# A change to a kernel

A Trainium2 kernel in raw Bass for eight cores. Each change is traced through the code before it is run; then its result is given, and at the end why.

## The inputs

From the reference program:

~~~python
kernel_name = 'mk_prb_d1_jaxref_1024_7a6278'
def setup_inputs(seed: int = 0):
    np.random.seed(seed)
    _w = jnp.asarray
    def _L0_attn_setup():
        import jax, jax.numpy as jnp
        import numpy as np
        LN_EPS = 1e-05
        key = jax.random.key(seed)
        ks = jax.random.split(key, 6)
        B, L, H, N = (4, 4096, 1024, 64)
        x = jax.random.normal(ks[0], (B, L, H), dtype=jnp.float32)
        gamma = jnp.ones((H,), dtype=jnp.float32)
        beta = jnp.zeros((H,), dtype=jnp.float32)
        LR = jax.random.normal(ks[1], (N,), dtype=jnp.float32)
        LI = jax.random.normal(ks[2], (N,), dtype=jnp.float32)
        CR = jax.random.normal(ks[3], (H, N), dtype=jnp.float32)
        CI = jax.random.normal(ks[4], (H, N), dtype=jnp.float32)
        D = jax.random.normal(ks[5], (H,), dtype=jnp.float32)
        return {'x': x, 'gamma': gamma, 'beta': beta, 'LR': LR, 'LI': LI, 'CR': CR, 'CI': CI, 'D': D}
    _L0_attn_in = _L0_attn_setup()
    def _L0_ffn_setup():
        import jax, jax.numpy as jnp
        import numpy as np
        B, S, H = (4, 2048, 1024)
        F = 4096
        E = 8
        JITTER_EPS = 0.01
        def _sparse_mixer_top2(scores, jitter_eps):
            vals, idx = jax.lax.top_k(scores, 2)
            neg_inf = -jnp.inf
            m1 = vals[:, :1]
            factor1 = jnp.maximum(jnp.abs(scores), m1)
            mask1 = (m1 - scores) / factor1 > 2 * jitter_eps
            p1 = jax.nn.softmax(jnp.where(mask1, neg_inf, scores), axis=-1)
            mult1 = jnp.take_along_axis(p1, idx[:, :1], axis=-1)[:, 0]
            m2 = vals[:, 1:2]
            factor2 = jnp.maximum(jnp.abs(scores), m2)
            mask2 = (m2 - scores) / factor2 > 2 * jitter_eps
            top1_onehot = jnp.arange(scores.shape[-1])[None, :] == idx[:, :1]
            s2 = jnp.where(top1_onehot, neg_inf, scores)
            p2 = jax.nn.softmax(jnp.where(mask2, neg_inf, s2), axis=-1)
            mult2 = jnp.take_along_axis(p2, idx[:, 1:2], axis=-1)[:, 0]
            return (mult1, mult2, idx)
        key = jax.random.key(seed)
        k0, k1, k2, k3, k4 = jax.random.split(key, 5)
        hidden_states = jax.random.normal(k0, (B, S, H), dtype=jnp.float32)
        gate_w = jax.random.normal(k1, (E, H), dtype=jnp.float32) * 0.02
        w1 = jax.random.normal(k2, (E, F, H), dtype=jnp.float32) * 0.02
        w2 = jax.random.normal(k3, (E, H, F), dtype=jnp.float32) * 0.02
        w3 = jax.random.normal(k4, (E, F, H), dtype=jnp.float32) * 0.02
        return {'hidden_states': hidden_states, 'gate_w': gate_w, 'w1': w1, 'w2': w2, 'w3': w3}
    _L0_ffn_in = _L0_ffn_setup()
    _d = {
        "L0_attn_x": _L0_attn_in["x"],
        "L0_attn_gamma": _L0_attn_in["gamma"],
        "L0_attn_beta": _L0_attn_in["beta"],
        "L0_attn_LR": _L0_attn_in["LR"],
        "L0_attn_LI": _L0_attn_in["LI"],
        "L0_attn_CR": _L0_attn_in["CR"],
        "L0_attn_CI": _L0_attn_in["CI"],
        "L0_attn_D": _L0_attn_in["D"],
        "L0_ffn_gate_w": _L0_ffn_in["gate_w"],
        "L0_ffn_w1": _L0_ffn_in["w1"],
        "L0_ffn_w2": _L0_ffn_in["w2"],
        "L0_ffn_w3": _L0_ffn_in["w3"],
    }
    _x0 = _d["L0_attn_x"]
    _d["L0_attn_x"] = jax.random.normal(jax.random.fold_in(jax.random.key(seed), 1), (1, 16384, 1024), dtype=_x0.dtype)
    del _x0
    return _d
~~~

## The kernel

This version passes the check below. Parts that the changes do not touch are left out, as marked.

~~~python
import math
import numpy as np
import concourse.bass as bass
import concourse.mybir as mybir
from concourse.bass_utils import run_bass_kernel_spmd
F32 = mybir.dt.float32
BF16 = mybir.dt.bfloat16
I32 = mybir.dt.int32
AF = mybir.ActivationFunctionType
OP = mybir.AluOpType
H = 1024
L = 16384
NCORE = 8
LC = L // NCORE
T = 128
NOWN = LC // T
NPRE = (L - LC) // T
# ... lines 18 to 29 stand in the diff
NF = F // 128
NBLK = 24
NSLOT = 40
EPS = 1e-5
JIT2 = 0.02
TWO_PI = float(np.float32(2.0 * math.pi))
TWO_PI_ERR = float(np.float64(TWO_PI) - 2.0 * math.pi)
# ... lines 37 to 43 stand in the diff
    for s in range(E * NSLOT):
        places += [s] * (1 if s % NSLOT < NF else DOWN_STEPS)
    steps, pe, act, ev = {}, {}, {}, {}
    at = 0
    pair_pe = []
    def put(name, n, least):
        nonlocal at
        while places[at] < least:
            at += 1
        steps.setdefault(places[at], []).append((name, n))
        at += 1
        return places[at - 1]
# ... lines 56 to 61 stand in the diff
        return last_group
    for p in range(NPAIR):
        for k in range(4):
# ... lines 65 to 72 stand in the diff
            done += 2
        pe.setdefault(here, []).append(("pair", p))
        pair_pe.append(here)
    group(groups)
    for h in range(2):
        put("affine", h, 0)
    for h in range(2):
        last = put("u", (0, h), 0)
    slot = last + 1
    y_slot = []
    for i in range(2 * NOWN + 1):
# ... lines 84 to 91 left out
        for name in ("prod_a", "prod_b", "prod_s"):
            last = put(name, i, slot + 1)
        if j + 1 < NOWN:
            put("state", i, 0)
            last = put("u", (j + 1, h), 0)
        slot = last if last % NSLOT >= NF else last + 1
    pool = {}
    for j in range(NOWN):
# ... lines 100 to 106 stand in the diff
            where, ready = (q, i), q * NSLOT + 2 * (i - 9) + 2
            if i >= NBLK:
                where, ready = (q + 1, i - NBLK), e
        pool.setdefault(where, []).append(j)
        assert j + 2 >= NOWN or ready + 2 <= y_slot[2 * (j + 2)], (j, ready, y_slot[2 * (j + 2)])
    assert slot < E * NSLOT
    return steps, pe, act, pool
def build_program():
    nc = bass.Bass("TRN2", target_bir_lowering=False)
    d_x = nc.dram_tensor("x_shift", [L, H], F32, kind="ExternalInput").ap()
    d_mask = nc.dram_tensor("mask_pre", [128, NPRE], F32, kind="ExternalInput").ap()
    d_gw = nc.dram_tensor("gate_wT", [H, E], F32, kind="ExternalInput").ap()
    d_w13 = nc.dram_tensor("w13", [E, 16, 128, 4096], F32, kind="ExternalInput").ap()
    d_w2 = nc.dram_tensor("w2", [E, 8, 128, 4096], F32, kind="ExternalInput").ap()
    d_cr = nc.dram_tensor("CR", [H, NST], F32, kind="ExternalInput").ap()
    d_ci = nc.dram_tensor("CI", [H, NST], F32, kind="ExternalInput").ap()
    d_gamma = nc.dram_tensor("gamma", [H], F32, kind="ExternalInput").ap()
    d_beta = nc.dram_tensor("beta", [H], F32, kind="ExternalInput").ap()
    d_D = nc.dram_tensor("Dvec", [H], F32, kind="ExternalInput").ap()
    d_lr = nc.dram_tensor("LR", [NST], F32, kind="ExternalInput").ap()
# ... lines 127 to 133 stand in the diff
    HTF = A("HTF", [128, 16 * CAP], F32)
# ... lines 135 to 141 stand in the diff
    SLOTI = A("SLOTI", [128, 2 * NOWN], I32)
    PASSI = A("PASSI", [128, 64], I32)
    XROW = A("XROW", [128, NX * 48], I32)
    LISTB = A("LISTB", [128, (E + NX) * NTT * 2], F32)
    ATAB = A("ATAB", [128, GRP * 128], BF16)
    FT = A("FT", [128, 8 * 128], BF16)
    TT = A("TT", [128, 3 * H], BF16)
    CC = A("CC", [128, 2 * H], BF16)
    GBB = A("GBB", [128, 2 * H], F32)
    SSB = A("SSB", [128, 3 * 512], F32)
    OWNS = A("OWNS", [128, 64], F32)
    PST = A("PST", [128, 64], F32)
    LAM = A("LAM", [128, 64], F32)
    MASKB = A("MASKB", [128, NPRE], BF16)
    KI32 = A("KI32", [128, 1], I32)
    WRK = A("WRK", [128, 4608], F32)
    RING = [RINGF[:, i * 2048:(i + 1) * 2048].bitcast(BF16) for i in range(8)]
    HT = HTF[:, :].bitcast(BF16)
# ... lines 160 to 166 stand in the diff
    C1, C2 = CC[:, 0:H], CC[:, H:2 * H]
    GB, BB = GBB[:, 0:H], GBB[:, H:2 * H]
    SB = [SSB[:, i * 512:(i + 1) * 512] for i in range(3)]
    R1, NB1, R2 = (OWNS[:, i * 16:(i + 1) * 16] for i in range(3))
    WB = WRK[:, :].bitcast(BF16)
    XP = [GB, BB, WRK[:, 0:H], WRK[:, H:2 * H]]
    NB = [WB[:, 4096 + i * H:4096 + (i + 1) * H] for i in range(4)]
    NR = [WB[:, i * H:(i + 1) * H] for i in range(2)]
    UB = [WB[:, 2048 + i * H:2048 + (i + 1) * H] for i in range(2)]
    PR = [WB[:, 4096 + i * 512:4096 + (i + 1) * 512] for i in range(4)]
    PQ = [WB[:, 6144 + i * 512:6144 + (i + 1) * 512] for i in range(2)]
    YT = [ATAB[:, :].bitcast(F32), WRK[:, 3584:4608]]
    RP = GBB[:, :]
    KF = GBB[:, 0:H]
    PTMP = WRK[:, 0:H]
# ... lines 182 to 188 stand in the diff
    GATEF = WRK[:, 4544:4608]
    ONEHOT, BEFORE, ONES = (ROUTEB[:, i * 128:(i + 1) * 128] for i in range(3))
    RSC = [RINGF[:, 7 * 2048 + i * 128:7 * 2048 + (i + 1) * 128] for i in range(16)]
    GATEC = RSC[10][:, 0:64]
# ... lines 193 to 199 left out
    PS = [nc.alloc_psum_tensor(f"PSF{i}", [128, 512], F32) for i in range(8)]
    PBT = PS[7][:, :].bitcast(BF16)
# ... lines 202 to 244 left out
        v.reduce_sum(per_tile(3), r3(RSC[4]), axis=mybir.AxisListType.X)
        v.reduce_max(per_tile(1), r3(RSC[8]), axis=mybir.AxisListType.X)
# ... lines 247 to 260 left out
        v.reduce_sum(per_tile(6), r3(RSC[4]), axis=mybir.AxisListType.X)
# ... lines 262 to 293 left out
            v.tensor_copy(SLOTI[:, k * NOWN:(k + 1) * NOWN], RSM[:, (8 + k) * 16:(9 + k) * 16])
        return v.drain()
    def o3(a):
        return a.rearrange("p (g o) -> p g o", o=1)
# ... lines 298 to 304 stand in the diff
        return v.drain()
    def pass_extra(v):
        n = RSM[:, 160:168]
        x = RSM[:, 168:176]
        tmp = RSM[:, 176:184]
        v.tensor_scalar(x, n, float(CAP), None, OP.is_gt)
        for i in range(NX):
            v.memset(RSC[9][:, i:i + 1], float(i))
# ... lines 313 to 321 left out
        cum, alt = RSC[0][:, 0:E], RSC[0][:, E:2 * E]
        v.tensor_copy(cum, x)
        v.drain()
        for step in (1, 2, 4):
# ... lines 326 to 328 left out
            cum, alt = alt, cum
        past, here = RSC[1][:, 0:NX * E], RSC[2][:, 0:NX * E]
# ... lines 331 to 338 left out
        en, xn_, nn = RSC[3][:, 0:NX], RSC[3][:, 8:8 + NX], RSC[3][:, 16:16 + NX]
        v.reduce_sum(o3(en), p3, axis=mybir.AxisListType.X)
# ... lines 341 to 345 left out
        v.reduce_sum(o3(nn), h3, axis=mybir.AxisListType.X)
        v.tensor_scalar(en, en, float(E - 1), None, OP.min)
        v.drain()
        start, off = RSC[3][:, 24:24 + NX], RSC[3][:, 32:32 + NX]
        v.tensor_tensor(start, order, xn_, OP.subtract)
        v.drain()
        v.tensor_scalar(start, start, float(CAP), float(CAP), OP.mult, OP.add)
        v.drain()
        v.tensor_sub(nn, nn, start)
# ... lines 355 to 369 stand in the diff
        v.tensor_tensor(rows, o3(en).broadcast_to([128, NX, 48]), per_pass(RSC[9][:, 16:64]), OP.mult)
        v.drain()
        v.tensor_tensor(rows, rows, per_pass(RSC[5][:, 0:48]), OP.add)
        v.drain()
        v.tensor_copy(XROW[:, :].rearrange("p (g c) -> p g c", c=48), rows)
        return v.drain()
    def inv_sqrt(v, y, val, bits, half, tmp, rounds):
        v.tensor_scalar(bits, val.bitcast(I32), 1, None, OP.arith_shift_right)
# ... lines 378 to 404 left out
    def double(v, tab, lo, hi, m, k):
        src, dst = tab[:, lo:lo + m], tab[:, hi:hi + m]
# ... lines 407 to 445 left out
    def advance(v, h, k, add):
        src, dst = SB[cur[h]], SB[cur[2]]
# ... lines 448 to 453 left out
    SEM_NAMES = (
# ... lines 455 to 460 left out
        "pre_in_0", "pre_in_1", "pre_in_2", "pre_in_3", "pre_st", "pre_x", "pre_mm", "grp", "gb_in",
        "nr_0", "nr_1", "u_rdy", "fwd_mm", "prod", "st_ev", "inv_mm", "y_ev", "y_add_0", "y_add_1",
        "base_out", "list_in", "row_0", "row_1", "row_2", "row_3", "row_4", "xt_tr", "xt_ev",
        "ring_0", "ring_1", "ring_2", "ring_3", "ring_4", "ring_5", "ring_6", "ring_7",
        "gu_mm", "silu", "gmul", "dn_mm", "dn_ev", "tail_mm", "tail_ev", "added",
        "adds_settled", "adds_done") + tuple("tail_%d" % q for q in range(E + NX)) \
        + tuple("list_%d" % q for q in range(E, E + NX)) + tuple("own_x_%d" % j for j in range(NOWN)) \
        + tuple("xn_st_%d" % j for j in range(NTT))
# ... lines 469 to 480 stand in the diff
        own = E * NBLK // 8
        n = b // 8 + 1
        return 16 * (n if n <= own else 2 * n - own)
    def ring_sem(b):
        return sm["ring_%d" % (b % 8)]
    def entry(eng, reg, col):
        eng.reg_load(reg, PASSI[0:1, col:col + 1])
# ... lines 488 to 494 stand in the diff
        for h in range(2):
            sp.dma_start(out=LAM[64 * h:64 * h + 64, 8:9], in_=d_lr.rearrange("(p one) -> p one", one=1),
                         allow_slow_non_contiguous=True).then_inc(sm["lam_in"], 16)
            sp.dma_start(out=LAM[64 * h:64 * h + 64, 9:10], in_=d_li.rearrange("(p one) -> p one", one=1),
                         allow_slow_non_contiguous=True).then_inc(sm["lam_in"], 16)
        sp.dma_start(out=GATEF.rearrange("p (hc e) -> p hc e", e=E),
                     in_=d_gw.rearrange("(hc p) e -> p hc e", p=128),
                     allow_slow_non_contiguous=True).then_inc(sm["gate_in"], 16)
        for j in range(NOWN):
            sp.dma_start(out=XOWN[j], in_=d_x[(NPRE + j) * T:(NPRE + j + 1) * T, :]).then_inc(sm["own_x_%d" % j], 16)
        c3 = CSTG.rearrange("p (hc n) -> p hc n", n=2 * NST)
        sp.dma_start(out=c3[:, :, 0:NST], in_=d_cr.rearrange("(hc p) n -> p hc n", p=128)).then_inc(sm["c_in"], 16)
        sp.dma_start(out=c3[:, :, NST:2 * NST],
                     in_=d_ci.rearrange("(hc p) n -> p hc n", p=128)).then_inc(sm["c_in"], 16)
        sp.dma_start(out=DROW, in_=d_D.unsqueeze(0)).then_inc(sm["c_in"], 16)
        sp.wait_ge(sm["empty_ids"], 1)
        sp.wait_ge(sm["empty_w"], 1)
        sp.dma_start(out=d_list.rearrange("(c s) w -> c (s w)", s=CAP), in_=EMPTY).then_inc(sm["empty_stored"], 16)
        for j in range(NOWN):
            sp.wait_ge(sm["own_x_%d" % j], 16)
            sp.dma_start(out=d_out[j * T:(j + 1) * T, :], in_=XOWN[j]).then_inc(sm["base_out"], 16)
        for j in range(NOWN):
            sp.wait_ge(sm["own_n"], j + 1)
# ... lines 518 to 527 stand in the diff
        for q in range(E):
            load_list(q, q * LSTR)
        sp.wait_ge(sm["tables"], 1)
        for c in range(NPRE):
            if c >= 4:
                sp.wait_ge(sm["pre_x"], c - 3)
            sp.dma_start(out=XP[c % 4], in_=d_x[c * T:(c + 1) * T, :]).then_inc(sm["pre_in_%d" % (c % 4)], 16)
        sp.wait_ge(sm["pre_x"], NPRE)
        sp.dma_start(out=GB, in_=d_gamma.unsqueeze(0).partition_broadcast(128)).then_inc(sm["gb_in"], 16)
        sp.dma_start(out=BB, in_=d_beta.unsqueeze(0).partition_broadcast(128)).then_inc(sm["gb_in"], 16)
        for j in range(NOWN):
            if j >= 2:
                sp.wait_ge(sm["u_rdy"], 2 * (j - 1))
            sp.dma_start(out=NR[j % 2], in_=d_xn[j * T:(j + 1) * T, :]).then_inc(sm["nr_%d" % (j % 2)], 16)
        sp.wait_ge(sm["extra_tab"], 1)
# ... lines 543 to 546 left out
        sp.wait_ge(sm["adds_done"], 1)
        sp.wait_ge(sm["base_out"], 16 * NOWN)
        for b in range(2):
            sp.wait_ge(sm["y_add_%d" % b], 16 * NOWN // 2)
        sp.wait_ge(sm["added"], 64 * E)
        sp.wait_ge(sm["adds_settled"], E)
    def gpsimd_prog(g):
# ... lines 554 to 564 left out
        for k in range(2):
            g.iota(ids[:, :, k, 0:1], [[T, NOWN], [1, 1]], base=0, channel_multiplier=1).then_inc(sm["token_ids"], 1)
# ... lines 567 to 569 left out
        g.iota(EMPTY.bitcast(I32).rearrange("p (a w) -> p a w", w=2)[:, :, 0:1],
               [[1, CAP], [0, 1]], base=LC, channel_multiplier=0).then_inc(sm["empty_ids"], 1)
        wide = g.alloc_register("wide")
        nx = g.alloc_register("extra_passes")
        def load_block(q, i, e):
            b = q * NBLK + i
            was, wi = (b - 8) // NBLK, (b - 8) % NBLK
# ... lines 577 to 583 stand in the diff
                return
            table = (d_w13 if i < 16 else d_w2).rearrange("e i p (h c) -> (e i p h) c", h=2)
            for h in range(2):
                c = (q - E) * 2 * NBLK + 2 * i + h
                g.indirect_dma_start(
                    out=RING[b % 8][:, h * 2048:(h + 1) * 2048], out_offset=None, in_=table,
                    in_offset=bass.IndirectOffsetOnAxis(ap=XROW[:, c:c + 1], axis=0)).then_inc(ring_sem(b), 16)
        def gather_rows(q):
            g.wait_ge(list_sem(q), 16 * E if q < E else 16)
# ... lines 593 to 610 stand in the diff
                add_tile(q, 4, sm["tail_%d" % q])
        def settle_adds(q):
            g.wait_ge(sm["added"], 64 * (q + 1))
            with g.If_ne(entry(g, wide, 28 + q), 0):
                g.wait_ge(sm["tail_%d" % q], 16)
            g.sem_inc(sm["adds_settled"], 1)
        own_added = [0]
        def add_ready(q, i):
            for j in POOL_STEPS.get((q, i), ()):
                g.wait_ge(sm["y_ev"], 2 * (j + 1))
                g.dma_start(out=d_out[j * T:(j + 1) * T, :], in_=YT[j % 2],
                            accum_op=OP.add).then_inc(sm["y_add_%d" % (j % 2)], 16)
                own_added[0] += 1
# ... lines 624 to 632 left out
        for k in range(2):
            for j in range(NOWN):
                g.indirect_dma_start(
                    out=d_list[:, :], out_offset=bass.IndirectOffsetOnAxis(
                        ap=SLOTI[:, k * NOWN + j:k * NOWN + j + 1], axis=0),
                    in_=ENTRY[:, j * 4 + k * 2:j * 4 + k * 2 + 2], in_offset=None).then_inc(sm["scattered"], 16)
        for b in range(NTT):
            g.wait_ge(sm["xn_st_%d" % b], 16 * len(range(b, NOWN, NTT)))
        g.wait_ge(sm["pad_stored"], 16 * NTT)
# ... lines 642 to 644 left out
        for q in range(E):
            for i in range(NBLK):
                add_ready(q, i)
# ... lines 648 to 652 left out
                    settle_own()
                    add_rows(q - 1)
                if i == 7 and q + 1 < E:
# ... lines 656 to 663 stand in the diff
        def extra(g, i):
            gather_rows(E + i)
            for b in range(NBLK):
# ... lines 667 to 671 left out
    def scalar_prog(s):
        s.wait_ge(sm["angles"], 1)
        s.activation(FAF, FP, AF.Sin, bias=NPI, scale=TWO_PI / 256.0)
        s.activation(FBF, LK, AF.Sin, bias=NPI, scale=TWO_PI / 256.0).then_inc(sm["waves"], 1)
# ... lines 676 to 683 left out
        s.activation(IA, FAF, AF.Identity, scale=WCOL)
# ... lines 685 to 687 left out
        s.activation(IAN, IA, AF.Identity, scale=-1.0)
# ... lines 689 to 691 left out
        def normal(j):
            s.wait_ge(sm["own_st"], j // 8 + 1)
            if j >= NTT:
                s.wait_ge(sm["xn_st_%d" % (j % NTT)], 16 * (j // NTT))
            s.activation(ROWS[j % NTT], XOWN[j], AF.Identity, bias=NB1[:, j:j + 1],
                         scale=R1[:, j:j + 1]).then_inc(sm["own_n"], 1)
        for j in range(NOWN):
            for h in range(2):
# ... lines 700 to 703 left out
                s.activation(XTF[n % 4], PS[n % 4][:, :], AF.Identity).then_inc(sm["xtv"], 1)
# ... lines 705 to 708 left out
        for k in range(4):
            s.wait_ge(sm["pow_tr"], k + 1)
            s.activation(ATAB[:, k * 512:(k + 1) * 512], PS[k][:, :], AF.Identity).then_inc(sm["pow_ev"], 1)
        s.activation(A1T, PS[3][:, 384:512], AF.Identity).then_inc(sm["pow_ev"], 1)
# ... lines 713 to 716 left out
        for h in range(2):
            hs = slice(h * 512, (h + 1) * 512)
            s.wait_ge(sm["resp_mm"], h + 1)
            s.activation(T1[:, hs], PS[h][:, :], AF.Identity)
            s.activation(T4[:, hs], PS[h][:, :], AF.Identity)
            s.activation(T2[:, hs], PS[2 + h][:, :], AF.Identity)
            s.drain()
            s.activation(T4[0:1, hs], PS[2 + h][0:1, :], AF.Identity)
# ... lines 725 to 742 stand in the diff
                    if j >= 2:
# ... lines 744 to 755 stand in the diff
                    s.wait_ge(sm["gu_mm"], u + 1)
# ... lines 757 to 781 stand in the diff
            experts(s, E + i)
        in_order(s, nx, extra)
    def tensor_prog(t):
# ... lines 785 to 791 left out
        def score(n):
            t.wait_ge(sm["xtv"], n + 1)
            j = n // 2
            for k in range(4):
                hc = 4 * (n % 2) + k
                mm = t.matmul(PS[7][:, j * 8:(j + 1) * 8], XTF[n % 4][:, k * 128:(k + 1) * 128],
                              GATEC[:, hc * E:(hc + 1) * E], start=(hc == 0), stop=(hc == 7), skip_group_check=True)
            mm.then_inc(sm["sc_mm"], 1)
        for n in range(2 * NOWN):
# ... lines 801 to 804 left out
            for k in range(4):
                hc = 4 * h + k
# ... lines 807 to 812 left out
        for hc in range(8):
# ... lines 814 to 826 left out
        t.matmul(PS[7][:, 256:384], ONES, ONEHOT, start=True, stop=True,
                 skip_group_check=True).then_inc(sm["rank_mm"], 1)
# ... lines 829 to 831 left out
        for i in range(GRP):
            mm = t.matmul(PS[6][:, 256:256 + NGRP], ATAB[:, i * 128:(i + 1) * 128], masks[:, i, :],
                          start=(i == 0), stop=(i == GRP - 1), skip_group_check=True)
        mm.then_inc(sm["gm_mm"], 1)
        t.wait_ge(sm["lags"], 1)
        t.wait_ge(sm["cs_ev"], 1)
        for h in range(2):
            mm = t.matmul(PS[4 + h][:, :], LK, C1F[:, h * 512:(h + 1) * 512], start=True, stop=True)
        mm.then_inc(sm["taps_mm"], 1)
# ... lines 841 to 847 left out
        wide = t.alloc_register("wide")
        rows = t.alloc_register("rows")
        flips = [0]
        halves = [0]
        def flip_rows(t, q, k):
            n = q * NTT + k
            t.wait_ge(sm["row_%d" % k], 16 * (q + 1))
            if n > 0:
                t.wait_ge(sm["xt_ev"], n)
# ... lines 857 to 859 left out
        def inverse(i, flipped):
# ... lines 861 to 863 left out
            t.wait_ge(sm["xt_ev"], flipped)
# ... lines 865 to 869 left out
            t.matmul(PS[7][:, :], IB, PR[3], start=False, stop=True,
                     skip_group_check=True).then_inc(sm["inv_mm"], 1)
        def forward(i):
# ... lines 873 to 878 left out
            mm = t.matmul(PS[5][:, :], FB, u, start=True, stop=True, skip_group_check=True)
            if j + 1 < NOWN:
                mm = t.matmul(PS[6][:, :], A1T, u, start=True, stop=True, skip_group_check=True)
            mm.then_inc(sm["fwd_mm"], 1)
        def prefix_pair(p):
            for c in (2 * p, 2 * p + 1):
                g, i = c // GRP, c % GRP
                t.wait_ge(sm["pre_x"], c + 1)
# ... lines 887 to 889 left out
                for h in range(2):
                    mm = t.matmul(PS[4 + h][:, :], a, NB[c % 4][:, h * 512:(h + 1) * 512], start=(i == 0),
                                  stop=(i == GRP - 1), skip_group_check=True)
            mm.then_inc(sm["pre_mm"], 1)
        def between(slot, flipped):
            for step, n in PE_STEPS.get(slot, ()):
                if step == "pair":
                    prefix_pair(n)
                if step == "half":
                    if n > 0:
                        inverse(n - 1, flipped)
                    if n < 2 * NOWN:
                        forward(n)
# ... lines 903 to 928 stand in the diff
                    if done > 0:
                        t.wait_ge(sm["y_ev"], done)
                    flip_rows(t, q + 1, (f - 16) // 2)
                if q + 1 < E and f >= 16:
# ... lines 933 to 982 stand in the diff
            flip_rows(t, 0, k)
        t.wait_ge(sm["resp_ev"], 2)
        t.wait_ge(sm["gm_ev"], 1)
        for q in range(E):
            experts(t, q)
        def extra(t, i):
            t.wait_ge(sm["y_ev"], 2 * NOWN)
            for k in range(NTT):
# ... lines 991 to 993 left out
    def vector_prog(v):
# ... lines 995 to 1001 left out
        v.sem_inc(sm["empty_w"], 1)
# ... lines 1003 to 1073 left out
        for j in range(NOWN):
            v.wait_ge(sm["own_x_%d" % j], 16)
            at = (j % 16) * 12
# ... lines 1077 to 1129 left out
        v.tensor_copy(PST[:, 48:48 + NGRP], PS[6][:, 256:256 + NGRP]).then_inc(sm["gm_ev"], 1)
# ... lines 1131 to 1136 left out
        v.tensor_add(KF[0:1], KF[0:1], DROW)
        v.drain().then_inc(sm["taps"], 1)
        pass_extra(v).then_inc(sm["extra_tab"], 1)
        v.wait_ge(sm["resp_ev"], 2)
# ... lines 1141 to 1148 stand in the diff
                    w = 1 if step == "stat1" else 0
                    c = 2 * n + w
                    v.wait_ge(sm["pre_in_%d" % (c % 4)], 16 * (c // 4 + 1))
                    v.bn_stats(PST[:, 12 * w:12 * w + 6], XP[c % 4][:, 0:512])
                    v.bn_stats(PST[:, 12 * w + 6:12 * w + 12], XP[c % 4][:, 512:1024])
                    v.drain()
                if step == "stat2":
                    for w in range(2):
                        v.bn_aggr(PST[:, 24 + 2 * w:26 + 2 * w], PST[:, 12 * w:12 * w + 12])
# ... lines 1158 to 1163 left out
                if step == "stat3":
# ... lines 1165 to 1168 left out
                    if n >= 2:
                        v.wait_ge(sm["pre_x"], 2 * n - 2)
# ... lines 1171 to 1173 left out
                    v.drain().then_inc(sm["pre_st"], 1)
                if step == "group":
                    g, h = n
                    if h == 0:
                        rs = PST[:, 56:58]
                        v.wait_ge(sm["pre_mm"], 8 * (g + 1))
# ... lines 1180 to 1185 left out
                        if g == 0:
                            v.wait_ge(sm["pad_stored"], 16 * NTT)
                    advance(v, h, 11, PS[4 + h][:, :]).then_inc(sm["grp"], 1)
                if step == "affine":
# ... lines 1190 to 1192 left out
                    src, dst = SB[cur[n]], SB[cur[2]]
# ... lines 1194 to 1224 left out
        def experts(v, q):
            for f in range(NF):
                for c in range(2):
                    u = unit(q, f, c)
# ... lines 1229 to 1236 stand in the diff
                    between(q * NSLOT + f)
            for k in range(8):
                if q < E:
                    between(q * NSLOT + NF + k)
        for k in range(NTT):
# ... lines 1242 to 1259 left out
def kernel(L0_attn_x, L0_attn_gamma, L0_attn_beta, L0_attn_LR, L0_attn_LI,
           L0_attn_CR, L0_attn_CI, L0_attn_D, L0_ffn_gate_w, L0_ffn_w1,
           L0_ffn_w2, L0_ffn_w3):
    x = np.ascontiguousarray(np.asarray(L0_attn_x, dtype=np.float32)[0])
    gate_wT = np.ascontiguousarray(np.asarray(L0_ffn_gate_w, np.float32).T)
    w1 = np.asarray(L0_ffn_w1, np.float32).reshape(E, 16, 2, 128, 8, 128)
    w3 = np.asarray(L0_ffn_w3, np.float32).reshape(E, 16, 2, 128, 8, 128)
    w13 = np.empty((E, 16, 128, 2, 2, 8, 128), np.float32)
# ... lines 1268 to 1274 stand in the diff
        "CR": np.ascontiguousarray(np.asarray(L0_attn_CR, np.float32)),
        "CI": np.ascontiguousarray(np.asarray(L0_attn_CI, np.float32)),
        "gamma": np.asarray(L0_attn_gamma, np.float32),
        "beta": np.asarray(L0_attn_beta, np.float32),
        "Dvec": np.asarray(L0_attn_D, np.float32),
        "LR": np.asarray(L0_attn_LR, np.float32),
        "LI": np.asarray(L0_attn_LI, np.float32),
# ... lines 1282 to 1307 left out
~~~

## The check

Each version is built for the chip and then run in the instruction-level simulator with its race detector on. The run must end, and the outputs must be finite and agree with the reference within bounds. A version can fail by a data race, a semaphore race, a deadlock, NaN or inf, wrong values, a read of memory that it has not written, or a refusal by the build. The simulator fills memory that was never written with NaN and refuses most reads of bytes that still belong to an earlier tile.

## Change 1, to the kernel above

~~~diff
--- before.py
+++ after.py
@@ -18,12 +18,14 @@
 GRP = 16
 NGRP = NPRE // GRP
 NPAIR = NPRE // 2
-CAP = 640
+CAP = 576
 LSTR = 4 * CAP
-CHUNK = ((0, 256), (256, 384))
-WIDTHS = (480, 512, 528, 560)
-NTT = CAP // T
-NX = 6
+CHUNK = ((0, 256), (256, 320))
+MIDWIDTH = 544
+TILE_ROWS = (128, 128, 128, 128, 64)
+NTT = len(TILE_ROWS)
+FULL = 4 * T
+NX = 7
 NST = 64
 E = 8
 F = 4096
@@ -37,7 +39,7 @@
 HALF_PI = 0.5 * math.pi
 PI_C = float(np.float32(math.pi))
 MAGIC = float(0x5F3759DF)
-PRE_SPAN = 5 * E * 9
+PRE_SPAN = 350
 DOWN_STEPS = 5
 def plan():
     places = []
@@ -56,6 +58,7 @@
     total = 4 * NPAIR + 2 * NGRP
     done = 0
     groups = 0
+    act_at = 0
     def group(g):
         for h in range(2):
             last_group = put("group", (g, h), pair_pe[8 * g + 7] + 1)
@@ -65,8 +68,11 @@
             at = max(at, done * PRE_SPAN // total)
             last = put("stat%d" % k, p, 0)
             done += 1
-        act.setdefault(last + 1, []).append(("norm", p))
-        here = last + 3
+        one = max(last + 1, act_at)
+        act_at = one if one % NSLOT >= NF else one + 1
+        act.setdefault(one, []).append(("norm", 2 * p))
+        act.setdefault(act_at, []).append(("norm", 2 * p + 1))
+        here = max(last + 3, act_at + 1)
         if p > 0 and p % 8 == 0:
             here = max(here, group(groups) + 1)
             groups += 1
@@ -100,7 +106,7 @@
         e = y_slot[2 * j + 1]
         q, r = e // NSLOT, e % NSLOT
         if r >= NF:
-            where, ready = (q + 1, (r - NF) // 4 * 4), e
+            where, ready = (q + 1, min(r - NF + 1, 7)), e
         else:
             i = r // 2 + 9
             i = 13 if i < 13 else i
@@ -127,7 +133,7 @@
     d_li = nc.dram_tensor("LI", [NST], F32, kind="ExternalInput").ap()
     d_out = nc.dram_tensor("out", [LC + CAP, H], F32, kind="ExternalOutput").ap()
     d_xn = nc.dram_tensor("xn_rows", [LC + CAP, H], BF16, kind="Internal").ap()
-    d_list = nc.dram_tensor("expert_lists", [E * LSTR, 2], F32, kind="Internal").ap()
+    d_list = nc.dram_tensor("expert_lists", [E * LSTR + CAP, 2], F32, kind="Internal").ap()
     DVE_STEPS, PE_STEPS, ACT_STEPS, POOL_STEPS = plan()
     A = nc.alloc_sbuf_tensor
     RINGF = A("RINGF", [128, 8 * 2048], F32)
@@ -135,7 +141,7 @@
     XTB = A("XTB", [128, 2 * 8 * CAP], BF16)
     ROWB = A("ROWB", [128, NTT * H], BF16)
     YBB = A("YBB", [128, NTT * H], F32)
-    SILT = A("SILT", [128, 2 * 384], BF16)
+    SILT = A("SILT", [128, 2 * 320], BF16)
     IDB = A("IDB", [128, 128], BF16)
     IDF = A("IDF", [128, 128], F32)
     ENTRY = A("ENTRY", [128, NOWN * 4], F32)
@@ -160,7 +166,8 @@
     XT = [XTB[:, 0:8 * CAP], XTB[:, 8 * CAP:16 * CAP]]
     ROWS = [ROWB[:, i * H:(i + 1) * H] for i in range(NTT)]
     YB = [YBB[:, i * H:(i + 1) * H] for i in range(NTT)]
-    XOWN = [HTF[:, i * H:(i + 1) * H] for i in range(10)] + YB + [XT[1][:, 0:2 * H].bitcast(F32)]
+    XOWN = [HTF[:, i * H:(i + 1) * H] for i in range(9)] + YB + [
+        XT[1][:, i * 2 * H:(i + 1) * 2 * H].bitcast(F32) for i in range(2)]
     XTF = [XT[0][:, i * H:(i + 1) * H].bitcast(F32) for i in range(4)]
     A1T, FA, FB, IA, IAN, IB, GP, GQ = (FT[:, i * 128:(i + 1) * 128] for i in range(8))
     T1, T2, T4 = (TT[:, i * H:(i + 1) * H] for i in range(3))
@@ -182,7 +189,7 @@
     C1F = WRK[:, H:2 * H]
     CSTG = SSB[:, 0:H]
     DROW = TT[0:1, 0:2 * H].bitcast(F32)
-    EMPTY = WRK[0:E * LSTR // CAP, 2048:2048 + 2 * CAP]
+    EMPTY = WRK[0:E * LSTR // CAP + 1, 2048:2048 + 2 * CAP]
     RSM = WRK[:, 3328:3712]
     ROUTEB = WRK[:, 3712:3904].bitcast(BF16)
     FAF, FBF, FP, LK, ONESF = (WRK[:, 3904 + i * 128:4032 + i * 128] for i in range(5))
@@ -298,7 +305,7 @@
     def pass_counts(v):
         n = RSM[:, 160:168]
         v.tensor_scalar(RSC[4][:, 0:8], n, float(CAP), None, OP.min)
-        v.tensor_scalar(RSC[4][:, 8:16], n, float(CAP - T), None, OP.is_gt)
+        v.tensor_scalar(RSC[4][:, 8:16], n, float(FULL), None, OP.is_gt)
         v.drain()
         v.tensor_copy(PASSI[:, 0:8], RSC[4][:, 0:8])
         v.tensor_copy(PASSI[:, 28:36], RSC[4][:, 8:16])
@@ -355,15 +362,13 @@
         v.tensor_scalar(off, start, 0.0, float(LSTR - CAP), OP.max, OP.min)
         v.drain()
         v.scalar_tensor_tensor(off, en, float(LSTR), off, OP.mult, OP.add)
-        v.tensor_scalar(RSC[4][:, 36:42], nn, float(CAP - T), None, OP.is_gt)
-        v.tensor_scalar(RSC[4][:, 8:14], nn, float(CAP), 0.0, OP.min, OP.max)
-        v.tensor_copy(RSC[4][:, 42:48], en)
-        v.drain()
-        v.tensor_copy(RSC[4][:, 48:54], off)
-        v.tensor_copy(RSC[4][:, 54:55], cum[:, E - 1:E])
-        v.drain()
-        v.tensor_copy(PASSI[:, 8:14], RSC[4][:, 8:14])
-        v.tensor_copy(PASSI[:, 36:55], RSC[4][:, 36:55])
+        v.tensor_scalar(RSC[4][:, 36:36 + NX], nn, float(FULL), None, OP.is_gt)
+        v.drain()
+        v.tensor_copy(RSC[4][:, 48:48 + NX], off)
+        v.tensor_copy(RSC[4][:, 56:57], cum[:, E - 1:E])
+        v.drain()
+        v.tensor_copy(PASSI[:, 36:36 + NX], RSC[4][:, 36:36 + NX])
+        v.tensor_copy(PASSI[:, 48:57], RSC[4][:, 48:57])
         def per_pass(a):
             return a.rearrange("p (o c) -> p o c", o=1).broadcast_to([128, NX, 48])
         rows = RINGF[:, 7 * 2048 + 6 * 128:7 * 2048 + 6 * 128 + NX * 48].rearrange("p (g c) -> p g c", c=48)
@@ -469,12 +474,16 @@
     sm = {n: nc.alloc_semaphore(n) for n in SEM_NAMES}
     def unit(q, f, c):
         return (q * NF + f) * 2 + c
-    def unit_bank(q, u):
-        return 2 * ((u + q) % 2)
-    def down(q, hh, t):
-        return q * 8 + hh * 4 + t
-    def down_bank(q, n):
-        return (n + 2 * (q % 2)) % 4
+    def unit_bank(u):
+        return 2 * (u % 2)
+    def down_pair(q, n, pair):
+        return q * 16 + 2 * n + pair + 1
+    def down_bank(qq, j):
+        return (3 * qq + j) % 4
+    def down_out(qq, k):
+        n = TILE_ROWS[k]
+        bank = PS[down_bank(qq, 0 if k == 4 else 1 + k // 2)]
+        return bank[0:n, (k % 2) * 256:(k % 2) * 256 + 256]
     def list_sem(q):
         return sm["list_in" if q < E else "list_%d" % q]
     def ring_full(b):
@@ -488,7 +497,7 @@
         return reg
     def in_order(eng, reg, body, i=0):
         if i < NX:
-            with eng.If_cmp(entry(eng, reg, 54), i, comp_op="IS_GT"):
+            with eng.If_cmp(entry(eng, reg, 56), i, comp_op="IS_GT"):
                 body(eng, i)
                 in_order(eng, reg, body, i + 1)
     def sync_prog(sp):
@@ -518,10 +527,11 @@
             sp.dma_start(out=d_xn[j * T:(j + 1) * T, :], in_=ROWS[j % NTT]).then_inc(sm["xn_st_%d" % (j % NTT)], 16)
         sp.wait_ge(sm["pad_zero"], 1)
         for t in range(NTT):
-            sp.dma_start(out=d_xn[LC + t * T:LC + (t + 1) * T, :],
-                         in_=SSB[:, 0:512].bitcast(BF16)).then_inc(sm["pad_stored"], 16)
+            n = TILE_ROWS[t]
+            sp.dma_start(out=d_xn[LC + t * T:LC + t * T + n, :],
+                         in_=SSB[0:n, 0:512].bitcast(BF16)).then_inc(sm["pad_stored"], 16)
         def load_list(q, row):
-            rows = d_list[row:row + CAP, :] if isinstance(row, int) else d_list[bass.ds(row, CAP), :]
+            rows = d_list[row:row + NTT * T, :] if isinstance(row, int) else d_list[bass.ds(row, NTT * T), :]
             sp.dma_start(out=LISTB[:, q * 2 * NTT:(q + 1) * 2 * NTT].rearrange("p (t w) -> p t w", w=2),
                          in_=rows.rearrange("(t p) w -> p t w", p=128)).then_inc(list_sem(q), 16)
         sp.wait_ge(sm["scattered"], 16 * 2 * NOWN)
@@ -577,7 +587,7 @@
             if b >= 8 and wi < 16:
                 g.wait_ge(sm["gu_mm"], unit(was, 2 * wi + 1, 1) + 1)
             elif b >= 8:
-                g.wait_ge(sm["dn_mm"], down(was, (wi - 16) // 4, 3) + 1)
+                g.wait_ge(sm["dn_mm"], down_pair(was, wi - 16, 1))
             if e is not None:
                 src = d_w13[e, i] if i < 16 else d_w2[e, i - 16]
                 g.dma_start(out=RING[b % 8], in_=src).then_inc(ring_sem(b), 16)
@@ -593,18 +603,20 @@
             if q > 0:
                 g.wait_ge(sm["xt_tr"], NTT * q)
             for t in range(NTT):
-                at = LISTB[:, (q * NTT + t) * 2:(q * NTT + t) * 2 + 1].bitcast(I32)
+                n = TILE_ROWS[t]
+                at = LISTB[0:n, (q * NTT + t) * 2:(q * NTT + t) * 2 + 1].bitcast(I32)
                 g.indirect_dma_start(
-                    out=ROWS[t], out_offset=None, in_=d_xn[:, :],
+                    out=ROWS[t][0:n, :], out_offset=None, in_=d_xn[:, :],
                     in_offset=bass.IndirectOffsetOnAxis(ap=at, axis=0)).then_inc(sm["row_%d" % t], 16)
         def add_tile(q, t, sem):
-            at = LISTB[:, (q * NTT + t) * 2:(q * NTT + t) * 2 + 1].bitcast(I32)
+            n = TILE_ROWS[t]
+            at = LISTB[0:n, (q * NTT + t) * 2:(q * NTT + t) * 2 + 1].bitcast(I32)
             g.indirect_dma_start(
                 out=d_out[:, :], out_offset=bass.IndirectOffsetOnAxis(ap=at, axis=0),
-                in_=YB[t], in_offset=None, compute_op=OP.add).then_inc(sem, 16)
+                in_=YB[t][0:n, :], in_offset=None, compute_op=OP.add).then_inc(sem, 16)
         def add_rows(q):
-            g.wait_ge(sm["dn_ev"], 8 * (q + 1))
-            g.wait_ge(sm["tail_ev"], 2 * (q + 1))
+            g.wait_ge(sm["dn_ev"], 16 * (q + 1))
+            g.wait_ge(sm["tail_ev"], 4 * (q + 1))
             for t in range(4):
                 add_tile(q, t, sm["added"])
             with g.If_ne(entry(g, wide, 28 + q), 0):
@@ -656,8 +668,8 @@
                     gather_rows(q + 1)
                 if i == 12 and q > 0:
                     settle_adds(q - 1)
-        add_ready(E, 0)
-        add_ready(E, 4)
+        for i in range(8):
+            add_ready(E, i)
         settle_own()
         add_rows(E - 1)
         settle_adds(E - 1)
@@ -725,18 +737,16 @@
             s.activation(T2[0:1, hs], PS[h][0:1, :], AF.Identity, scale=0.0)
             s.drain().then_inc(sm["resp_ev"], 1)
         s.wait_ge(sm["pass_tab"], 1)
-        wide = s.alloc_register("wide")
         nx = s.alloc_register("extra_passes")
         def between(slot):
             for step, n in ACT_STEPS.get(slot, ()):
                 if step == "norm":
-                    s.wait_ge(sm["pre_st"], n + 1)
-                    for c in (2 * n, 2 * n + 1):
-                        if c >= 4:
-                            s.wait_ge(sm["pre_mm"], c // 2 - 1)
-                        k = c % 4
-                        s.activation(NB[k], XP[k], AF.Identity, bias=PST[:, 44 + k:45 + k],
-                                     scale=PST[:, 40 + k:41 + k]).then_inc(sm["pre_x"], 1)
+                    s.wait_ge(sm["pre_st"], n // 2 + 1)
+                    if n >= 4:
+                        s.wait_ge(sm["pre_mm"], n // 2 - 1)
+                    k = n % 4
+                    s.activation(NB[k], XP[k], AF.Identity, bias=PST[:, 44 + k:45 + k],
+                                 scale=PST[:, 40 + k:41 + k]).then_inc(sm["pre_x"], 1)
                 if step == "y":
                     j, h = n // 2, n % 2
                     s.wait_ge(sm["inv_mm"], n + 1)
@@ -744,12 +754,12 @@
                         s.wait_ge(sm["y_add_%d" % (j % 2)], 16 * (j // 2))
                     s.activation(YT[j % 2][:, h * 512:(h + 1) * 512], PS[7][:, :],
                                  AF.Identity).then_inc(sm["y_ev"], 1)
-        def weigh(q, hh, t, src):
-            w = (q * NTT + t) * 2 + 1
-            return s.activation(YB[t][:, hh * 512:(hh + 1) * 512], src[:, :], AF.Identity,
-                                scale=LISTB[:, w:w + 1])
+        def weigh(q, qq, k):
+            n = TILE_ROWS[k]
+            w = (q * NTT + k) * 2 + 1
+            return s.activation(YB[k][0:n, qq * 256:(qq + 1) * 256], down_out(qq, k), AF.Identity,
+                                scale=LISTB[0:n, w:w + 1])
         def experts(s, q):
-            entry(s, wide, 28 + q)
             for f in range(NF):
                 for c in range(2):
                     u = unit(q, f, c)
@@ -757,25 +767,24 @@
                     if u >= 2:
                         s.wait_ge(sm["gmul"], u - 1)
                     n = CHUNK[c][1]
-                    s.activation(SILT[:, (u % 2) * 384:(u % 2) * 384 + n], PS[unit_bank(q, u)][:, 0:n],
+                    s.activation(SILT[:, (u % 2) * 320:(u % 2) * 320 + n], PS[unit_bank(u)][:, 0:n],
                                  AF.Silu).then_inc(sm["silu"], 1)
                 if q < E:
                     between(q * NSLOT + f)
             s.wait_ge(list_sem(q), 16 * E if q < E else 16)
             if q > 0:
                 s.wait_ge(sm["adds_settled"], q)
-            for hh in range(2):
-                with s.If_ne(wide, 0):
-                    s.wait_ge(sm["tail_mm"], 2 * q + hh + 1)
-                    weigh(q, hh, 4, PS[down_bank(q, hh * 5)]).then_inc(sm["tail_ev"], 1)
-                with s.Else():
-                    s.sem_inc(sm["tail_ev"], 1)
-                for t in range(4):
-                    d = down(q, hh, t)
-                    s.wait_ge(sm["dn_mm"], d + 1)
-                    weigh(q, hh, t, PS[down_bank(q, hh * 5 + 1 + t)]).then_inc(sm["dn_ev"], 1)
-                    if q < E:
-                        between(q * NSLOT + NF + hh * 4 + t)
+            for n in range(8):
+                qq = n // 2
+                if n % 2 == 1:
+                    s.wait_ge(sm["tail_mm"], 4 * q + qq + 1)
+                    weigh(q, qq, 4).then_inc(sm["tail_ev"], 1)
+                    for pair in range(2):
+                        s.wait_ge(sm["dn_mm"], down_pair(q, n, pair))
+                        for k in (2 * pair, 2 * pair + 1):
+                            weigh(q, qq, k).then_inc(sm["dn_ev"], 1)
+                if q < E:
+                    between(q * NSLOT + NF + n)
         for q in range(E):
             experts(s, q)
         def extra(s, i):
@@ -903,26 +912,41 @@
         inverses = []
         for slot in range(E * NSLOT):
             inverses.append(sum(1 for k in range(slot) for step, n in PE_STEPS.get(k, ()) if step == "half" and n > 0))
-        def gate_up(q, width):
-            xt = XT[q % 2]
+        def gate_up_unit(q, f, c, n):
+            b = q * NBLK + f // 2
+            u = unit(q, f, c)
+            o = CHUNK[c][0]
+            for m in range(2):
+                for hc in range(8):
+                    w = ((f % 2) * 16 + m * 8 + hc) * 128
+                    mm = t.matmul(PS[unit_bank(u) + m][:, 0:n], RING[b % 8][:, w:w + 128],
+                                  XT[q % 2][:, hc * CAP + o:hc * CAP + o + n],
+                                  start=(hc == 0), stop=(hc == 7), skip_group_check=True)
+            return mm
+        def gate_up(q):
             for f in range(NF):
                 b = q * NBLK + f // 2
                 if f % 2 == 0:
                     t.wait_ge(ring_sem(b), ring_full(b))
-                for c, (o, n) in enumerate(CHUNK):
+                for c in range(2):
                     u = unit(q, f, c)
-                    n = min(n, width - o)
                     if u >= 2:
                         t.wait_ge(sm["gmul"], u - 1)
-                    if q > 0 and f == 0:
-                        t.wait_ge(sm["dn_ev"], 8 * q - (2 if c == 0 else 0))
-                    for m in range(2):
-                        for hc in range(8):
-                            w = ((f % 2) * 16 + m * 8 + hc) * 128
-                            mm = t.matmul(PS[unit_bank(q, u) + m][:, 0:n], RING[b % 8][:, w:w + 128],
-                                          xt[:, hc * CAP + o:hc * CAP + o + n],
-                                          start=(hc == 0), stop=(hc == 7), skip_group_check=True)
-                    mm.then_inc(sm["gu_mm"], 1)
+                    if q > 0 and f == 0 and c == 0:
+                        t.wait_ge(sm["tail_ev"], 4 * q)
+                        t.wait_ge(sm["dn_ev"], 16 * q - 4)
+                    if q > 0 and f == 0 and c == 1:
+                        t.wait_ge(sm["dn_ev"], 16 * q)
+                    if c == 0 or q >= E:
+                        gate_up_unit(q, f, c, CHUNK[c][1]).then_inc(sm["gu_mm"], 1)
+                        continue
+                    with t.If_cmp(rows, FULL, comp_op="IS_LE"):
+                        gate_up_unit(q, f, c, FULL - CHUNK[c][0]).then_inc(sm["gu_mm"], 1)
+                    with t.Else():
+                        with t.If_cmp(rows, MIDWIDTH, comp_op="IS_LE"):
+                            gate_up_unit(q, f, c, MIDWIDTH - CHUNK[c][0]).then_inc(sm["gu_mm"], 1)
+                        with t.Else():
+                            gate_up_unit(q, f, c, CHUNK[c][1]).then_inc(sm["gu_mm"], 1)
                 flipped = NTT * (q + 1)
                 if q + 1 < E and f in (16, 18, 20, 22, 24):
                     done = inverses[q * NSLOT + f]
@@ -933,50 +957,59 @@
                     flipped += min((f - 16) // 2 + 1, NTT)
                 if q < E:
                     between(q * NSLOT + f, flipped)
-        def fitting(q, widths):
-            if not widths:
-                gate_up(q, CAP)
-                return
-            with t.If_cmp(rows, widths[0], comp_op="IS_LE"):
-                gate_up(q, widths[0])
-            with t.Else():
-                fitting(q, widths[1:])
+        def project(q, n, k):
+            b = q * NBLK + 16 + n
+            rows_k = TILE_ROWS[k]
+            for i in range(16):
+                f = (n % 2) * 16 + i
+                opens = f == 0 and k % 2 == 0
+                mm = t.matmul(down_out(n // 2, k), HT[:, f * CAP + k * T:f * CAP + k * T + rows_k],
+                              RING[b % 8][:, i * 256:(i + 1) * 256],
+                              start=opens, stop=(f == NF - 1), skip_group_check=True)
+            return mm
+        def short_tile(q, n):
+            if n % 2 == 0:
+                project(q, n, 4)
+            else:
+                project(q, n, 4).then_inc(sm["tail_mm"], 1)
+        def down_projection(q):
+            flipped = NTT * (q + 2 if q + 1 < E else q + 1)
+            for n in range(8):
+                b = q * NBLK + 16 + n
+                qq = n // 2
+                t.wait_ge(ring_sem(b), ring_full(b))
+                if n == 0:
+                    t.wait_ge(sm["gmul"], unit(q, NF - 1, 0) + 1)
+                if n == 1:
+                    t.wait_ge(sm["gmul"], unit(q, NF - 1, 1) + 1)
+                if n % 2 == 0 and qq >= 2:
+                    t.wait_ge(sm["dn_ev"], 16 * q + 4 * (qq - 1))
+                if q < E:
+                    with t.If_ne(wide, 0):
+                        short_tile(q, n)
+                    if n % 2 == 1:
+                        with t.Else():
+                            t.sem_inc(sm["tail_mm"], 1)
+                else:
+                    short_tile(q, n)
+                for pair in range(2):
+                    if n == 0 and pair == 1:
+                        t.wait_ge(sm["gmul"], unit(q, NF - 1, 1) + 1)
+                    if n % 2 == 0 and qq >= 1 and pair == 0:
+                        t.wait_ge(sm["tail_ev"], 4 * q + qq)
+                    if n % 2 == 0 and qq >= 1 and pair == 1:
+                        t.wait_ge(sm["dn_ev"], 16 * q + 4 * (qq - 1) + 2)
+                    project(q, n, 2 * pair)
+                    project(q, n, 2 * pair + 1).then_inc(sm["dn_mm"], 1)
+                if q < E:
+                    between(q * NSLOT + NF + n, flipped)
         def experts(t, q):
-            entry(t, wide, 28 + q)
-            entry(t, rows, q)
+            if q < E:
+                entry(t, wide, 28 + q)
+                entry(t, rows, q)
             t.wait_ge(sm["xt_ev"], NTT * (q + 1))
-            fitting(q, WIDTHS if q < E else ())
-            flipped = NTT * (q + 2 if q + 1 < E else q + 1)
-            def project(hh, k, first):
-                dst = PS[down_bank(q, hh * 5 + (0 if k == 4 else 1 + k))]
-                if first and hh == 0:
-                    t.wait_ge(sm["gmul"], unit(q, NF - 1, 0) + 1)
-                for f in range(NF):
-                    b = q * NBLK + 16 + hh * 4 + f // 8
-                    if first and f % 8 == 0:
-                        t.wait_ge(ring_sem(b), ring_full(b))
-                    if first and hh == 0 and f == NF - 1:
-                        t.wait_ge(sm["gmul"], unit(q, NF - 1, 1) + 1)
-                    mm = t.matmul(dst[:, :], HT[:, f * CAP + k * T:f * CAP + (k + 1) * T],
-                                  RING[b % 8][:, (f % 8) * 512:(f % 8 + 1) * 512],
-                                  start=(f == 0), stop=(f == NF - 1), skip_group_check=True)
-                return mm
-            for hh in range(2):
-                if hh == 1:
-                    t.wait_ge(sm["dn_ev"], down(q, 0, 0) + 1)
-                with t.If_ne(wide, 0):
-                    project(hh, 4, True).then_inc(sm["tail_mm"], 1)
-                with t.Else():
-                    t.sem_inc(sm["tail_mm"], 1)
-                for k in range(4):
-                    n = hh * 5 + 1 + k
-                    if n == 4 or n == 9:
-                        t.wait_ge(sm["tail_ev"], 2 * q + hh + 1)
-                    elif n > 5:
-                        t.wait_ge(sm["dn_ev"], down(q, (n - 4) // 5, (n - 4) % 5 - 1) + 1)
-                    project(hh, k, k == 0).then_inc(sm["dn_mm"], 1)
-                    if q < E:
-                        between(q * NSLOT + NF + hh * 4 + k, flipped)
+            gate_up(q)
+            down_projection(q)
         for k in range(NTT):
             if k == 0:
                 t.wait_ge(sm["entries"], 1)
@@ -1141,8 +1174,9 @@
         v.drain().then_inc(sm["tables"], 1)
         def take_rows(q, k):
             v.wait_ge(sm["xt_tr"], q * NTT + k + 1)
-            dst = XT[q % 2].rearrange("p (hc n) -> p hc n", n=CAP)[:, :, k * T:(k + 1) * T]
-            v.tensor_copy(dst, PBT[:, 0:1024].rearrange("p (hc n) -> p hc n", n=T)).then_inc(sm["xt_ev"], 1)
+            n = TILE_ROWS[k]
+            dst = XT[q % 2].rearrange("p (hc n) -> p hc n", n=CAP)[:, :, k * T:k * T + n]
+            v.tensor_copy(dst, PBT[:, 0:1024].rearrange("p (hc n) -> p hc n", n=T)[:, :, 0:n]).then_inc(sm["xt_ev"], 1)
         def between(slot):
             for step, n in DVE_STEPS.get(slot, ()):
                 if step in ("stat0", "stat1"):
@@ -1229,8 +1263,8 @@
                     v.wait_ge(sm["silu"], u + 1)
                     o, n = CHUNK[c]
                     v.tensor_mul(HT[:, f * CAP + o:f * CAP + o + n],
-                                 SILT[:, (u % 2) * 384:(u % 2) * 384 + n],
-                                 PS[unit_bank(q, u) + 1][:, 0:n]).then_inc(sm["gmul"], 1)
+                                 SILT[:, (u % 2) * 320:(u % 2) * 320 + n],
+                                 PS[unit_bank(u) + 1][:, 0:n]).then_inc(sm["gmul"], 1)
                 if q + 1 < E and f in (16, 18, 20, 22, 24):
                     take_rows(q + 1, (f - 16) // 2)
                 if q < E:
@@ -1268,7 +1302,7 @@
     w13[:, :, :, :, 0] = w1.transpose(0, 1, 5, 2, 4, 3)
     w13[:, :, :, :, 1] = w3.transpose(0, 1, 5, 2, 4, 3)
     w13 = w13.reshape(E, 16, 128, 4096)
-    w2 = np.asarray(L0_ffn_w2, np.float32).reshape(E, 2, 512, 4, 8, 128)
+    w2 = np.asarray(L0_ffn_w2, np.float32).reshape(E, 4, 256, 2, 16, 128)
     w2 = np.ascontiguousarray(w2.transpose(0, 1, 3, 5, 4, 2)).reshape(E, 8, 128, 4096)
     com = {
         "gate_wT": gate_wT, "w13": w13, "w2": w2,
~~~

### Trace

1. Hunks in order.
- Constants: CAP 640→576, CHUNK (0,256),(256,320), TILE_ROWS ending in 64, FULL=512, NX=7, PRE_SPAN 350.
- plan(): the two norms of a pair get separate ACT slots; POOL position is min(r-NF+1, 7).
- Buffers: d_list gains CAP rows, SILT narrows, XOWN is 9 HTF + 5 YB + 2 XT[1], EMPTY has one more partition.
- pass_counts and pass_extra: PASSI columns move, the count goes to 56.
- Banks: unit_bank by parity, down_bank (3qq+j)%4, two tiles per bank.
- Sync and Pool: pad stores, 640-row list loads, 64-row tail gathers and adds, ring release by down_pair.
- Scalar: single norms, 256-column weigh, tail weigh unconditional.
- Tensor: gate_up branches only on c=1; down_projection walks n=0..7.
- Vector: take_rows trims; tensor_mul uses 320. Host: w2 is repacked.

2. Shapes. HTF has 16*576=9216 fp32, exactly nine XOWN tiles. XT[1] has 4608 bf16 and two XOWN tiles need 4096. EMPTY spans WRK 2048..3200, below RSM at 3328. Its partitions are 18432/576+1=33, and d_list has 19008=33*576 rows. The highest list read ends at 18432-576+640=18496, inside. Pad stores end at LC+512+64, inside LC+576. HT ends at 32*576=18432 bf16, the size of HTF.

3. Is NX=7 enough, and do its tables fit? A core has 4096 entries; seven experts of 577 use 4039 and an eighth extra pass would need more than 4096. RSC[3] groups sit at strides of 8, so 7 fit. rows is 7*48=336 columns from RSC[6], short of RSC[9] (384 further). The flags go to PASSI 36..42, offsets to 48..54, count to 56, read by `entry(eng, reg, 56)`.

4. `v.tensor_copy(PASSI[:, 48:57], RSC[4][:, 48:57])` reads column 55, which this function does not write. Is it unwritten memory? `v.reduce_sum(per_tile(3), r3(RSC[4]), ...)` consumes that scratch block in routing, so it carries earlier finite data. No printed line reads PASSI column 55. The readers at sync lines 543-546 are left out; the printed offset base 48 has not moved.

5. w2 packing: H splits as 4×256, F as 2×16×128. After the transpose, block n=2*qq+half holds [p, i*256+col]. project uses f=(n%2)*16+i and RING columns i*256, output quarter n//2. They agree.

6. PSUM bits. Pair 0 of qq=0 uses bank 1: k=0 in columns 0..255, k=1 in 256..511. `opens = f == 0 and k % 2 == 0`. The k=0 start clears the bank's bits on all four quadrants, then k=1's f=0 matmul finds its columns clear and overwrites. At n=1 both add, f=16..31. The PSUM page allows this: first_mm only on the first group, disjoint columns. k=4 is alone in its bank with its own start.

7. Bank reuse. (tail, pair0, pair1) per qq: 0: 0,1,2; 1: 3,0,1; 2: 2,3,0; 3: 1,2,3.
- qq=0: tail and pair 0 follow gmul of unit(31,0), which frees banks 0,1; pair 1 waits for unit(31,1).
- qq=1: tail bank 3 follows the n=1 gmul wait; bank 0 waits tail_ev 4q+1; bank 1 waits dn_ev 16q+2.
- qq=2: tail bank 2 waits dn_ev 16q+4; bank 3 tail_ev 4q+2; bank 0 dn_ev 16q+6.
- qq=3: bank 1 waits 16q+8; bank 2 tail_ev 4q+3; bank 3 dn_ev 16q+10.
- Next expert: c=0 (banks 0,1) waits tail_ev 4q and dn_ev 16q-4, covering qq=2 pair 1 and the qq=3 tail; c=1 waits 16q.
Every reuse has its wait.

8. Tail not wide: `t.sem_inc(sm["tail_mm"], 1)` is a sequencer increment, no completion signal. Can Scalar then read a bank PE still writes? Banks 0,3,2,1 in turn. Bank 0 was last filled by gate units finished before the gmul wait; bank 3 likewise; bank 2 by qq=0 pair 1 and bank 1 by qq=1 pair 1, both already awaited by Scalar through dn_mm. Their next writers wait tail_ev. The data are stale but written and finite, they go to YB[4], and add_rows skips that tile.

9. HT readiness. The n=0 tail reads f 0..15 columns 512..575, complete once unit(31,0) is multiplied. n=1 reads f=31 after its wait. With rows ≤544, columns 544..575 come from stale PSUM columns 288..319, finite; those are padding rows with list weights meant to be empty. For 512 or fewer rows the tail is skipped.

10. Counts. dn_mm: 2 per n, 16 per expert; down_pair(q,n,1)=16q+2n+2, reached after block n's last read. dn_ev 4 per qq, 16 per expert; tail_ev and tail_mm 4. add_rows waits 16(q+1) and 4(q+1). The three gate_up branches each increment gu_mm once.

11. Tail rows 64..127. gather_rows fills ROWS[4][0:64]; the transpose line is left out, but the upper half holds data from normal(14). The upper half of LISTB's last tile is loaded and unused. XT[1] is first overwritten at q=0, f=16; HT and YB reuse rests on waits in left-out lines.

12. Does the split norm deadlock? Norm(p) waits for pair p-2 on PE, at slot last(p-2)+3 or act_at+1. Stats two pairs apart span at least 8 places, at least one slot, so PE's slot is at most one past the norm's. At even n, PE needs Scalar's weigh of slot n-1, which precedes that slot's between(). At odd n, it needs no dn_ev. In gate slots, stats take one slot each, so norm 2p+1 one slot later precedes stat1(p+2). A group pushes `at` forward, so later norms move too. PE's pair slot exceeds act_at, and PST reuse still waits pre_x.

13. Pool position: with r-NF=3, the add sits at i=4, after load 3 was freed by PE's n=3. For r-NF=7 it is i=7, and PE's n=7 needs only blocks already issued. `for i in range(8): add_ready(E, i)` covers the last expert. The index where add_rows sits is left out; if it came before a late add_ready, Scalar's y wait could close a cycle. The printed lines do not show that. The plan's asserts cannot be fully evaluated, but the span shrinks from 360 to 350 places, leaving more room.

14. Weighing. No printed line yields a fault. The riskiest new access is Scalar's unconditional tail read of a bank without a fresh matmul; `t.wait_ge(sm["tail_ev"], 4 * q + qq)` and the next expert's `t.wait_ge(sm["tail_ev"], 4 * q)` close it. Remaining risk is a scheduling cycle or assert in unseen lines. The forecast is a pass.

Verdict before the run: it passes the check (chance of passing: 80 in 100).

### Result

The version passed the check. It also gave the right result on a Trainium2 chip.

## Why change 1 passed

A near version failed with a data race:

~~~text
RaceCondition: Single-core race (core 0)
READ(WRK) without proper synchronization with prior op WRITE(WRK) that updates pre_in_3 to 96, but this READ only waited on pre_in_3 >= 80. The prior op is SDMA packets on HWDGE queue of SP (qSPDynamicHW) engines 0,1,2,3,4,5,6,7,8,9,10,11,12,13,14,15 (#93 on engine 0).
Prior Instruction I-196 :  SP DMACopy out=[dt.float32@WRK_set+1024:[[4608, 128], [1, 1024]]] in=[dt.float32@x_shift_set+3014656:[[1024, 128], [1, 1024]]] queue=qSPDynamicHW mode=Copy oob_is_err=True cce_op=AluOpType.bypass single_packet=False ant_dge_precooked=True  update:S[pre_in_3]+=16
[cut]
~~~

From that version to this one:

~~~diff
--- before.py
+++ after.py
@@ -59,4 +59,5 @@
     done = 0
     groups = 0
+    act_at = 0
     def group(g):
         for h in range(2):
@@ -68,7 +69,9 @@
             last = put("stat%d" % k, p, 0)
             done += 1
-        act.setdefault(last + 1, []).append(("norm", 2 * p))
-        act.setdefault(last + 2, []).append(("norm", 2 * p + 1))
-        here = last + 3
+        one = max(last + 1, act_at)
+        act_at = one if one % NSLOT >= NF else one + 1
+        act.setdefault(one, []).append(("norm", 2 * p))
+        act.setdefault(act_at, []).append(("norm", 2 * p + 1))
+        here = max(last + 3, act_at + 1)
         if p > 0 and p % 8 == 0:
             here = max(here, group(groups) + 1)
@@ -104,5 +107,5 @@
         q, r = e // NSLOT, e % NSLOT
         if r >= NF:
-            where, ready = (q + 1, r - NF + 1), e
+            where, ready = (q + 1, min(r - NF + 1, 7)), e
         else:
             i = r // 2 + 9
@@ -666,6 +669,6 @@
                 if i == 12 and q > 0:
                     settle_adds(q - 1)
-        add_ready(E, 0)
-        add_ready(E, 4)
+        for i in range(8):
+            add_ready(E, i)
         settle_own()
         add_rows(E - 1)
~~~

The easiest place to break is the order of the prefix norms. The load `sp.wait_ge(sm["pre_x"], c - 3)` counts norms and does not name them, so the count holds only if Scalar issues norms in chunk order.

The near version put them at `last + 1` and `last + 2`. By the printed plan, group 0 takes places 62 and 63. Pair 9's stats then take 64 to 67 and pair 10's take 68 to 71, so both end in slot 39. Slot 40 gets norms 18 and 20, and slot 41 gets norms 19 and 21. Norm 20 therefore raises `pre_x` to 20 before norm 19 has run.

That count releases the load of chunk 23 into `XP[3]`. The message fits: source offset 3014656 is row 2944, chunk 23, and `pre_in_3` goes to 96. The reader waited only for 80, which is chunk 19. The reader's line is cut; likely it is norm 19's activation.

This version starts each pair at `one = max(last + 1, act_at)`. Pair 9 gets slots 40 and 41, and pair 10 gets 41 and 42. Within slot 41, norm 19 was appended before norm 20, so the count again means every earlier chunk. The rule comes from the code, and the message shows the breach.

The trace in hindsight. Step 1 is false in one point: it says that the two norms of a pair get separate ACT slots, but `act_at = one if one % NSLOT >= NF else one + 1` puts both in the same slot where `one` is a down-projection slot. The other steps hold. The outcome was reached without the deciding point, though. Step 12 handled the split norm only as a deadlock question and relied on "PST reuse still waits pre_x", without asking whether `pre_x` is raised in chunk order. Step 14 named the tail read of an unrefilled bank as the riskiest access; steps 7 and 8 do close that with correct banks and counts. Steps 11 and 13 rested partly on left-out lines: the tail transpose, the buffer reuse waits and the place of `add_rows`. The pass settles the plan's asserts and a cycle there for this build, and the chip run gave the right result.

To carry over. When a planner splits work that raises one counting semaphore over several slots, list the resulting issue order where a neighbouring step bunches two items into one slot, and check that each count still stands for the item its waiter reuses.
